# A change to a kernel

A Trainium2 kernel in raw Bass. Each change is traced through the code before it is run; then its result is given, and at the end why.

## The inputs

From the reference program:

~~~python
kernel_name = 'mk_prb_d1_jaxref_r8_7c9216'
~~~

The reference program's inputs, by name, type and shape:

~~~text
L0_attn_x: float32 [1, 2048, 256]
L0_attn_Wqkv: float32 [768, 256]
L0_attn_Wout: float32 [256, 256]
L0_ffn_gate_w: float32 [32, 256]
L0_ffn_w11: float32 [32, 128, 256]
L0_ffn_w33: float32 [32, 128, 256]
L0_ffn_w22: float32 [32, 256, 128]
L0_ffn_sw1: float32 [256, 256]
L0_ffn_sw2: float32 [256, 256]
L0_ffn_sw3: float32 [256, 256]
~~~

## The kernel

This version passes the check below. Parts that the changes do not touch are left out, as marked.

~~~python
from contextlib import ExitStack
import numpy as np
import concourse.bass as bass
from concourse import mybir
ALU = mybir.AluOpType
ACT = mybir.ActivationFunctionType
AX = mybir.AxisListType
F32 = mybir.dt.float32
BF16 = mybir.dt.bfloat16
I32 = mybir.dt.int32
U32 = mybir.dt.uint32
F16 = mybir.dt.float16
P = 128
T = 2048
NT = T // P
D = 256
DC = D // P
H = 16
DH = D // H
HG = 4
NG = H // HG
GW = HG * DH
E = 32
INTER = 128
G = 8
EG = E // G
TOPK_G = 4
TOPK = 6
ROUTE_SCALE = 2.5
EPS = 1e-5
SLOT_TILES = T * TOPK // P + E
SLOTS = SLOT_TILES * P
ATTN_SCALE = DH ** -0.5
TERMS = 6
KQ = TERMS * DH
KM = KQ + 3
CH = 512
NCH = T // CH
TPC = CH // P
QT4 = NT // 4
NB = 4
FT = 4
XR = 8
HOT = 4
XW = D + E
AHEAD = 4
TOKENS_FROM, TOKENS_TO = 8, 50
EXPERTS_AT = (1, NCH - 1)
PROJECT_FROM = 146
VW = 32
MASKED = -1e30
SATURATED = 16.6355
GONE = -1e30
SENTINEL = 1e38
PICKED = 2e38
C_QK, C_V, C_G, C_U, C_L = 0, 2 * D, 3 * D, 4 * D, 5 * D
C_END = C_L + E
EARLY, LATE = slice(0, QT4), slice(QT4, NT)
SPLIT = 3
SLOT_TERM = ((0, 0, 1, 1, 0, 2), (0, 1, 0, 1, 2, 0))
COLS = 2 * D // P
STORES = 2 * TERMS * 2
ROUTE_PIECES, SLOT_PIECES = 13, 14
def strips(g, c):
    return [("mx", g, c, t, j, p) for t in range(TPC * c, TPC * c + TPC) for j in range(HG // 2) for p in range(c + 1)]
def projections(tiles):
    order = [("oT", tiles[0])]
    for t in tiles:
        if t + 1 in tiles:
            order.append(("oT", t + 1))
        order.append(("oM", t))
    return order
def due(goals, at):
    upto = 0
    for (a0, n0), (a1, n1) in zip(goals, goals[1:]):
        if at > a0:
            upto = n0 + -(-(n1 - n0) * (min(at, a1) - a0) // (a1 - a0))
    return upto
def whole_order():
    key_blocks = [(g, c, kb) for g in range(NG) for c in range(NCH) for kb in range(TPC * (c + 1))]
    scores, score_goals = [], [(0, 0)]
    for c in range(1, NCH):
        scores += strips(0, c)
        score_goals.append((4 * (key_blocks.index((0, c, 0)) - 1), len(scores)))
    score_goals[-1] = (4 * (key_blocks.index((0, NCH - 1, 0)) - 1), len(scores))
    for g in range(1, NG):
        for c in range(NCH):
            scores += strips(g, c)
        score_goals.append((4 * (key_blocks.index((g, NCH - 1, 0)) - 2), len(scores)))
    tokens = [("tok", u) for u in range(NT // 2)]
    token_goals = [(0, 0), (4 * TOKENS_FROM, 0), (4 * TOKENS_TO, len(tokens))]
    ready = NT - TPC
    ends = projections(range(ready))
    end_goals = [(0, 0), (4 * PROJECT_FROM, 0), (4 * (len(key_blocks) - 1), len(ends))]
    chain = [("route", i) for i in range(ROUTE_PIECES)]
    chain += [("counts",), ("slots", 0), ("ranks",)] + [("slots", i) for i in range(1, 7)]
    chain += [("owner",)] + [("slots", i) for i in range(7, SLOT_PIECES)]
    order = []
    for step in strips(0, 0):
        order += [step, chain.pop(0)]
    opening = len(order)
    order += [("mc", 0, 0), ("mt", 0, 0)]
    fills = [[scores, score_goals, 0], [tokens, token_goals, 0], [ends, end_goals, 0]]
    later = []
    at = 0
    def some(everything=False):
        nonlocal at
        at += 1
        for fill in fills:
            steps, goals, done = fill
            upto = len(steps) if everything else max(done, due(goals, at))
            for step in steps[done:upto]:
                order.append(step)
                if step[0] == "mx" and step == strips(step[1], step[2])[-1]:
                    order.append(("mc", *step[1:3]))
                    later.append((at + 4, ("mt", *step[1:3])))
            fill[2] = upto
        for _ in range(2):
            if chain:
                order.append(chain.pop(0))
        for when, step in [x for x in later if x[0] <= at]:
            order.append(step)
            later.remove((when, step))
    def values(pending):
        order.append(("pv", *pending))
        if pending[2] == TPC * (pending[1] + 1) - 1:
            order.append(("oe", *pending[:2]))
            later.append((at + 4, ("ot", *pending[:2])))
            if pending[1] == NCH - 1:
                order.append(("v4", pending[0] + 1))
    pending = []
    for g, c, kb in key_blocks:
        if (g, c, kb) == (*EXPERTS_AT, 0):
            for block in pending:
                values(block)
            order.append(later.pop()[1])
            pending = []
            before = len(order)
        order.append(("st", g, c, kb, 0))
        some()
        order.append(("st", g, c, kb, 1))
        some()
        if len(pending) == 2:
            values(pending.pop(0))
        order.append(("st", g, c, kb, 2))
        some()
        order.append(("st", g, c, kb, 3))
        some()
        pending.append((g, c, kb))
    some(True)
    assert not later and not chain
    order += [("pv", *block) for block in pending] + [("oe", *pending[-1][:2]), ("ot", *pending[-1][:2])]
    return order[:opening], order[opening:before], order[before:] + projections(range(ready, NT))
def places(order, belongs):
    return {step: n for n, step in enumerate(step for step in order if belongs(step))}
def banks_in_turn(order):
    bank_of, last_in, free, n = {}, {}, [4, 5], 0
    for step in order:
        if step == ("slots", SLOT_PIECES - 1):
            free.insert(0, 7)
        elif for_scalar(step):
            b = free.pop(0)
            free.append(b)
            bank_of[step] = (b, last_in.get(b))
            last_in[b] = n
            n += 1
    return bank_of
def for_scalar(step):
    return step[0] == "st"
def for_vector(step):
    return step[0] in ("mx", "mt", "ot", "oT", "oM", "tok")
def parity(group):
    return group % 2
def layer(nc, x, wqkvT, sw1T, sw3T, gateT, sw2T, woutT, wexp, cos, sin, out):
    xn_dram = nc.dram_tensor("normed_rows", [T, XW], F32, kind="Internal").ap()
    term_rows = nc.dram_tensor("term_rows", [2, H, TERMS, DH, T], BF16, kind="Internal").ap()
    yg_dram = nc.dram_tensor("expert_rows", [SLOTS, D], F32, kind="Internal").ap()
    opening, early, late = whole_order()
    order = opening + early + late
    A_AT, D_AT = places(order, for_scalar), places(order, for_vector)
    A_BANK = banks_in_turn(order)
    PV_AT = places(order, lambda step: step[0] == "pv")
    OE_AT = places(order, lambda step: step[0] == "oe")
    MC_AT = places(order, lambda step: step[0] == "mc")
    with ExitStack() as ctx:
        def sb(name, shape, dt=F32):
            return ctx.enter_context(nc.sbuf_tensor(name, shape, dt))
        def sem(name):
            return ctx.enter_context(nc.semaphore(name))
        d_ring = [ctx.enter_context(nc.psum_tensor(f"vector_banks{i}", [P, 2, 512], F32)) for i in range(2)]
        bank = [d_ring[0][:, 0, :], d_ring[0][:, 1, :], d_ring[1][:, 0, :], d_ring[1][:, 1, :]]
        bank += [ctx.enter_context(nc.psum_tensor(f"bank{i}", [P, 512], F32)) for i in range(4, 8)]
        pv_bank, gu_bank = bank[6], bank[7]
        def carve(region, words):
            at = 0
            def take(shape, dt=F32):
                nonlocal at
# ... lines 198 to 211 left out
        QW = HG * T // 2
        EARLY_WORDS = 15360
        first_words = sb("at_first", [P, EARLY_WORDS])
        at_first = carve(first_words, EARLY_WORDS)
        before = carve(turned[:, 2 * QW:3 * QW], QW)
# ... lines 217 to 221 left out
        res = sb("res", [P, NT, D])
# ... lines 223 to 230 left out
        identb = sb("identb", [P, P], BF16)
# ... lines 232 to 259 left out
        lo_hot = [counting([P, TOPK, P], F16) for b in range(HOT)]
        hi_hot = [counting([P, TOPK, P], F16) for b in range(HOT)]
        row_i = routing([P, P], I32)
        count_from_0 = counting([P, P], F16)
        count_from_1 = counting([P, P], F16)
        token_i = routing([P, NT], I32)
        token = counting([P, NT])
        hi_i = routing([P, NT, TOPK], U32)
        hi = counting([P, NT, TOPK])
        lo1 = counting([P, NT, TOPK])
# ... lines 270 to 276 left out
        ends = sb("ends", [P, E])
# ... lines 278 to 284 left out
        slot_i = sb("slot_i", [P, NT, TOPK], U32)
        tok_i = sb("tok_i", [P, SLOT_TILES], U32)
        slot_w = sb("slot_w", [P, SLOT_TILES])
        tok_sum = sb("tok_sum", [P, SLOT_TILES])
        QK = turned[:, :].bitcast(BF16)
        def q_turned(rows, j, q0, w):
            return QK[rows, j * T + q0:j * T + q0 + w]
        def k_turned(par, rows, j, k0, w):
            at = (1 + par) * HG * T + j * T + k0
            return QK[rows, at:at + w]
        def term_bank(t, kind):
            at = 7 if kind else {NT - 2: 5, NT - 1: 4}.get(t, 0)
            return bank[at][:, 0:SPLIT * P].bitcast(BF16).rearrange("p (n a w) -> p n a w", a=2, w=P)
        V4 = sb("V4", [P, NT, HG, VW])
        more_probs = first_words[:, 0:2 * 2 * CH]
        PT = [half[:, i * 2 * CH:(i + 1) * 2 * CH].rearrange("p (h q) -> p h q", q=CH)
              for half, i in ((probs, 0), (probs, 1), (probs, 2), (probs, 3), (more_probs, 0), (more_probs, 1))]
        mask_q = sb("mask_q", [P, P], BF16)
        mask_k = sb("mask_k", [P, P], BF16)
        mpart = sb("mpart", [P, TPC, HG, NCH])
        mneg = sb("mneg", [P, TPC * HG])
        mrem = sb("mrem", [P, TPC * HG])
        mcat = sb("mcat", [P, TPC * HG, 3], BF16)
        oT = sb("oT", [P, CH])
        rden = sb("rden", [P, TPC, HG])
        wt = xn_all[:, 0:NB * 3, :].rearrange("p (b a) d -> p b (a d)", b=NB)
        wt_flat = xn_all[:, 0:NB * 3, :].rearrange("p a d -> p (a d)")
        xg = ffn([P, XR, XW])
        otT = [ffn([P, DC, P]) for b in range(2)]
        xgT = [ffn_probs([P, DC, P]) for b in range(2)]
        eth = [ffn_probs([P, INTER]) for b in range(2)]
        em = [ffn_probs([P, INTER]) for b in range(2)]
        eh = [ffn_probs([P, INTER]) for b in range(2)]
        ehT = [ffn_probs([P, P]) for b in range(2)]
        ysb = [ffn_probs([P, FT, D]) for b in range(2)]
        names = """x_in w_in tables_in w2_in xn_stored ident_made counts_made
            var_ready root_ready scales_ready xn_ready qk_ready xT_psum xT_ready proj_done rope_done proj_read act_ready hm_ready hT_psum hT_ready
            shared_done shared_added terms_made terms_turned terms_read terms_stored ones_made ones_in
            sig_exp pick_ready counted counts_read ranked ranks_read owner_ready owner_psum owner_row_ready plan_ready slots_ready
            routed weights_stored hot_made tok_ready slot_w_made
            vector_bank_full vector_bank_read scalar_bank_full scalar_bank_read
            v4_ready mcat_ready pv_done o_read
            exp_x_psum exp_x_ready gu_done gate_ready exp_h_ready exp_hT_psum exp_hT_ready y_done y_read weights_in written""".split()
        s = {n: sem(n) for n in names}
        rows_in = [sem(f"rows_in{b}") for b in range(XR)]
        q_in = [sem(f"q_in{c}") for c in range(NCH)]
        k_in = [[sem(f"k_in{b}_{c}") for c in range(NCH)] for b in range(2)]
        y_stored = [sem(f"y_stored{b}") for b in range(2)]
        combined = [sem(f"combined{b}") for b in range(AHEAD)]
        block = ctx.enter_context(nc.Block())
        @block.sync
        def _(sp):
            def load_x(tiles):
                sp.dma_start(res[:, tiles, :], x[tiles.start * P:tiles.stop * P, :].rearrange("(t p) d -> p t d", p=P)
                             ).then_inc(s["x_in"], 16)
# ... lines 340 to 350 left out
            sp.dma_start(QK[KQ:KM, HG * T:2 * HG * T].rearrange("p (a n) -> p a n", n=P),
                         onesb[0:KM - KQ, :].unsqueeze(1).to_broadcast([KM - KQ, HG * T // P, P])).then_inc(s["ones_made"], 16)
            def load_terms(kind, g, c):
                at, arrived = (0, q_in[c]) if kind == 0 else ((1 + parity(g)) * HG * T, k_in[parity(g)][c])
                sp.dma_start(QK[0:KQ, at:at + HG * T].rearrange("p (h q) -> p h q", q=T)[:, :, c * CH:(c + 1) * CH],
                             term_rows[kind, g * HG:(g + 1) * HG, :, :, c * CH:(c + 1) * CH].rearrange("h s d t -> (s d) h t")
                             ).then_inc(arrived, 16)
            def store_weights(quarter):
                sp.wait_ge(s["routed"], quarter + 1)
                rows = xn_dram[quarter * QT4 * P:(quarter + 1) * QT4 * P, :].rearrange("(t p) d -> p t d", p=P)
                sp.dma_start(rows[:, :, D:XW], wgt[:, quarter * QT4:(quarter + 1) * QT4, :]).then_inc(s["weights_stored"], 16)
            def used(g, c):
                sp.wait_ge(s["scalar_bank_full"], A_AT["st", g, c, TPC * (c + 1) - 1, HG - 1] + 1)
            for quarter in range(4):
                sp.wait_ge(s["xn_ready"], QT4 * (quarter + 1))
                rows = xn_dram[quarter * QT4 * P:(quarter + 1) * QT4 * P, :].rearrange("(t p) d -> p t d", p=P)
                sp.dma_start(rows[:, :, 0:D], xn_all[:, quarter * QT4:(quarter + 1) * QT4, :]).then_inc(s["xn_stored"], 16)
                if quarter:
                    store_weights(quarter - 1)
# ... lines 370 to 376 left out
                for kind in range(2):
                    load_terms(kind, 0, quarter)
            def load(e, b, first=False):
                if not first:
                    end = sp.value_load(ends_row[0:1, bass.ds(e - NB, 1)], min_val=1, max_val=SLOT_TILES + 1)
                if not first or b:
                    sp.wait_ge(s["weights_in"], 16 * e)
                if not first:
                    sp.wait_ge(s["y_done"], end)
                    e = sp.snap(e, min_val=0, max_val=E - 1)
                sp.dma_start(wt[:, b, :], wexp[bass.ds(e, 1), :, :].rearrange("e p n -> (e p) n")).then_inc(s["weights_in"], 16)
            sp.wait_ge(s["shared_added"], NT)
            for c in range(NCH):
                load_terms(1, 1, c)
            sp.wait_ge(s["ones_made"], 16)
            sp.dma_start(QK[KQ:KM, 2 * HG * T:3 * HG * T], QK[KQ:KM, HG * T:2 * HG * T]).then_inc(s["ones_in"], 16)
            store_weights(3)
            sp.wait_ge(s["plan_ready"], 1)
            sp.wait_ge(s["xn_stored"], 16 * 4)
            for b in range(NB):
                load(b, b, True)
# ... lines 398 to 413 left out
                used(2, c)
                load_terms(0, 3, c)
            for t in range(NT):
                sp.wait_ge(s["vector_bank_read"], D_AT["oM", t] + 1)
                sp.dma_start(out[t * P:(t + 1) * P, :], res[:, t, :]).then_inc(s["written"], 16)
            sp.wait_ge(s["written"], 16 * NT)
        @block.gpsimd
        def _(gp):
            gp.memset(V4[:, :, :, :], 0.0)
            gp.memset(ident[:, :], 0.0)
            gp.memset(identb[:, :], 0.0)
            gp.memset(mask_q[:, :], 0.0)
            gp.memset(mask_k[:, :], 0.0)
            gp.memset(triu[:, :], 1.0)
            gp.memset(onesb[:, :], 1.0)
            gp.memset(ones_e[:, :], 1.0)
            gp.memset(gx[:, :, G:], SENTINEL)
            gp.memset(ex[:, :, E:], SENTINEL)
            gp.iota(tile_i[:, :], [[0, 1]], base=0, channel_multiplier=P)
            gp.iota(row_i[:, :], [[1, P]], base=0, channel_multiplier=0)
            gp.iota(token_i[:, :], [[P, NT]], base=0, channel_multiplier=1)
            gp.drain()
            gp.tensor_copy(count_from_0[:, :], row_i[:, :])
            gp.tensor_copy(token[:, :], token_i[:, :])
            gp.drain()
            gp.tensor_scalar(count_from_1[:, :], count_from_0[:, :], 1.0, None, ALU.add)
            gp.drain()
            gp.memset(V4[:, :, :, DH:DH + 1], 1.0)
            for m in (ident, identb):
                gp.affine_select(out=m[:, :], in_=m[:, :], compare_op=ALU.not_equal, fill=1.0, base=0,
                                 pattern=[[-1, P]], channel_multiplier=1)
            gp.affine_select(out=mask_q[:, :], in_=mask_q[:, :], compare_op=ALU.is_ge, fill=MASKED, base=0,
                             pattern=[[-1, P]], channel_multiplier=1)
            gp.affine_select(out=mask_k[:, :], in_=mask_k[:, :], compare_op=ALU.is_ge, fill=MASKED, base=0,
                             pattern=[[1, P]], channel_multiplier=-1)
            gp.affine_select(out=triu[:, :], in_=triu[:, :], compare_op=ALU.is_gt, fill=0.0, base=0,
                             pattern=[[1, P]], channel_multiplier=-1)
            gp.tensor_copy(tile_at[:, :], tile_i[:, :]).then_inc(s["ident_made"], 1)
            def split_terms(t, b):
                gp.wait_ge(s["qk_ready"], t + 1)
                if t >= 2:
                    gp.wait_ge(s["terms_turned"], 2 * (t - 1))
                gp.tensor_copy(split[b][:, 0, :], qk[b][:, :])
                gp.drain()
                gp.tensor_tensor(left[:, :], qk[b][:, :], split[b][:, 0, :], ALU.subtract)
                gp.drain()
                gp.tensor_copy(split[b][:, 1, :], left[:, :])
                gp.drain()
                gp.tensor_tensor(split[b][:, 2, :], left[:, :], split[b][:, 1, :], ALU.subtract).then_inc(s["terms_made"], 1)
                gp.drain()
            def gated_up(t, b):
                gp.wait_ge(s["hm_ready"], t + 1)
                if t >= 2:
                    gp.wait_ge(s["hT_psum"], t - 1)
                gp.tensor_tensor(hb[b][:, :], hm[b][:, :], u1[b][:, :], ALU.mult).then_inc(s["act_ready"], 1)
                gp.drain()
            for t in range(NT - 1):
                split_terms(t, t % 2)
                gated_up(t, t % 2)
            gated_up(NT - 1, (NT - 1) % 2)
            split_terms(NT - 1, (NT - 1) % 2)
            gp.wait_ge(s["slots_ready"], 1)
            for t in range(NT):
                if t >= HOT:
                    gp.wait_ge(s["vector_bank_full"], D_AT["tok", (t - HOT) // 2] + 1)
                for j in range(TOPK):
                    gp.tensor_scalar(lo_hot[t % HOT][:, j, :], count_from_1[:, :], lo1[:, t, j:j + 1], None, ALU.is_equal)
                    last = gp.tensor_scalar(hi_hot[t % HOT][:, j, :], count_from_0[:, :], hi[:, t, j:j + 1],
                                            token[:, t:t + 1], ALU.is_equal, ALU.mult)
                last.then_inc(s["hot_made"], 1)
            gp.wait_ge(s["xn_stored"], 16 * 4)
            gp.wait_ge(s["weights_stored"], 16 * 4)
            gp.wait_ge(s["tok_ready"], 1)
            gp.wait_ge(s["plan_ready"], 1)
            def take_weights(n):
                e = gp.value_load(owner_row[0:1, n:n + 1], min_val=0, max_val=E - 1)
                gp.wait_ge(rows_in[n % XR], 16 * (n // XR + 1))
                gp.tensor_copy(slot_w[:, n:n + 1], xg[:, n % XR, bass.ds(D + e, 1)]).then_inc(s["slot_w_made"], 1)
            for n in range(SLOT_TILES):
                if n >= XR:
                    gp.wait_ge(s["exp_x_psum"], n - XR + 1)
                    gp.wait_ge(s["slot_w_made"], n - XR + 1)
                gp.indirect_dma_start(xg[:, n % XR, :], None, xn_dram,
                                      bass.IndirectOffsetOnAxis(ap=tok_i[:, n:n + 1], axis=0)).then_inc(rows_in[n % XR], 16)
                if n >= 3:
                    take_weights(n - 3)
            for n in range(SLOT_TILES - 3, SLOT_TILES):
                take_weights(n)
            for h in range(2):
                gp.wait_ge(y_stored[h], 16 * (SLOT_TILES // (2 * FT)))
            gp.wait_ge(s["shared_added"], NT)
            def combine(tiles):
                for j in range(TOPK):
                    for t in tiles:
                        if t >= AHEAD or j:
                            gp.wait_ge(combined[t % AHEAD], 16 * (TOPK * (t // AHEAD) + j))
                        gp.indirect_dma_start(res[:, t, :], None, yg_dram,
                                              bass.IndirectOffsetOnAxis(ap=slot_i[:, t, j:j + 1], axis=0),
                                              compute_op=ALU.add).then_inc(combined[t % AHEAD], 16)
            for tiles in range(0, NT, AHEAD):
                combine(range(tiles, tiles + AHEAD))
        @block.scalar
        def _(act):
            A = nc.scalar.activation
            def copy(dst, src):
                return A(dst, src, ACT.Copy)
            def norm(t):
                A(xn_all[:, t, :], res[:, t, :], ACT.Identity, bias=shift[:, t:t + 1], scale=rstd[:, t:t + 1]
                  ).then_inc(s["xn_ready"], 1)
            def row_turned(t, b, early=False):
                act.wait_ge(s["xT_psum"], t + 1)
                if not early:
                    act.wait_ge(s["proj_done"], t - 1)
                copy(xT[b][:, :, :], bank[0][:, 0:D].rearrange("p (c n) -> p c n", n=P)).then_inc(s["xT_ready"], 1)
            def proj_read(t, b, early=False):
                act.wait_ge(s["proj_done"], t + 1)
                if not early:
                    act.wait_ge(s["act_ready"], t - 1)
                A(th[b][:, :], bank[3 + b][:, D:2 * D], ACT.Tanh, scale=0.5)
                A(g1[b][:, :], bank[3 + b][:, D:2 * D], ACT.Copy, scale=0.5)
                copy(v_all[:, bass.ds(t, 1), :].rearrange("p a n -> p (a n)"), bank[3 + b][:, 0:D])
                copy(u1[b][:, :], bank[5][:, 0:D])
                copy(logit[:, bass.ds(t, 1), :].rearrange("p a n -> p (a n)"), bank[5][:, D:D + E]).then_inc(s["proj_read"], 1)
            def hidden_turned(t, b, early=False):
                act.wait_ge(s["hT_psum"], t + 1)
                if not early:
                    act.wait_ge(s["shared_done"], t - 1)
                copy(hT[b][:, :, :], bank[7][:, 0:D].rearrange("p (c n) -> p c n", n=P)).then_inc(s["hT_ready"], 1)
            def terms_turned(t, kind):
                act.wait_ge(s["terms_turned"], 2 * t + (1 if kind else 2))
                if t >= 2 * QT4:
                    act.wait_ge(s["terms_stored"], 16 * STORES * (t // QT4 - 1))
                copy(staged[t // QT4 % 2][:, :, 2 * kind:2 * kind + 2, t % QT4 * P:(t % QT4 + 1) * P],
                     term_bank(t, kind)).then_inc(s["terms_read"], 1)
            def gate_exp(quarter):
                act.drain()
                A(sig[:, bass.ds(QT4 * quarter, QT4), :], logit[:, bass.ds(QT4 * quarter, QT4), :], ACT.Exp,
                  scale=-1.0).then_inc(s["sig_exp"], 1)
# ... lines 552 to 580 left out
            def take_v(group):
                copy(V4[:, :, :, 0:DH], v_all[:, :, group * GW:(group + 1) * GW].rearrange("p t (h d) -> p t h d", d=DH)
                     ).then_inc(s["v4_ready"], 1)
            def attend(steps, pvs, score_steps):
                for step in steps:
                    n = A_AT.get(step)
                    if step[0] == "pv":
                        pvs += 1
                    elif step[0] == "oe":
                        _, g, c = step
                        act.wait_ge(s["pv_done"], pvs)
                        before_it = [x for x in OE_AT if OE_AT[x] == OE_AT[step] - 1]
                        if before_it:
                            act.wait_ge(s["vector_bank_full"], D_AT["ot", before_it[0][1], before_it[0][2]] + 1)
                        copy(oT[:, :], pv_bank[:, :]).then_inc(s["o_read"], 1)
                    elif step[0] == "st":
                        _, g, c, kb, h = step
                        width = min(CH, CH - (kb - TPC * c) * P)
                        v = score_steps
                        score_steps += 1
                        act.wait_ge(s["scalar_bank_full"], n + 1)
                        if pvs >= 2:
                            act.wait_ge(s["pv_done"], pvs - (h >= 2))
                        A(PT[v // 2 % 6][:, v % 2, 0:width], bank[A_BANK[step][0]][:, 0:width], ACT.Exp).then_inc(s["scalar_bank_read"], 1)
                    elif step[0] == "v4":
                        act.wait_ge(s["pv_done"], pvs)
                        take_v(step[1])
                return pvs, score_steps
            take_v(0)
            pvs, score_steps = attend(early, 0, 0)
            def gate(n):
                act.wait_ge(s["gu_done"], n + 1)
                if n >= 2:
                    act.wait_ge(s["exp_h_ready"], n - 1)
                A(eth[n % 2][:, :], bank[2 + n % 2][:, 0:INTER], ACT.Tanh, scale=0.5).then_inc(s["gate_ready"], 1)
            def turn(n):
                act.wait_ge(s["exp_hT_psum"], n + 1)
                if n >= 2:
                    act.wait_ge(s["y_done"], n)
                copy(ehT[n % 2][:, :], bank[4 + n % 2][:, 0:P]).then_inc(s["exp_hT_ready"], 1)
            def keep_y(n):
                h = n // FT % 2
                act.wait_ge(s["y_done"], n + 2)
                if n % FT == 0 and n >= 2 * FT:
                    act.wait_ge(y_stored[h], 16 * (n // (2 * FT)))
                copy(ysb[h][:, n % FT, :], bank[6 + n % 2][:, 0:D]).then_inc(s["y_read"], 1)
                if n % FT == FT - 1:
                    act.wait_ge(s["y_read"], n + 1)
                    act.dma_start(yg_dram[(n - FT + 1) * P:(n + 1) * P, :].rearrange("(a p) d -> p a d", p=P),
                                  ysb[h][:, :, :]).then_inc(y_stored[h], 16)
# ... lines 631 to 641 left out
        def _(dve):
            V = nc.vector
            def rope(t, b):
# ... lines 645 to 648 left out
                def heads(a):
                    return a.rearrange("p (c h d) -> p c h d", c=2, d=DH)
# ... lines 651 to 657 left out
                dve.drain()
                V.tensor_tensor(qk[b][:, :], rope_c[:, :], rope_s[:, :], ALU.add).then_inc(s["qk_ready"], 1)
            def shared_act(t, b, early):
                dve.wait_ge(s["proj_read"], t + 1)
                if not early:
                    dve.wait_ge(s["act_ready"], t - 1)
                V.scalar_tensor_tensor(out=hm[b][:, :], in0=th[b][:, :], scalar=1.0, in1=g1[b][:, :],
                                       op0=ALU.add, op1=ALU.mult).then_inc(s["hm_ready"], 1)
                dve.drain()
            def shared_add(t):
                dve.wait_ge(s["shared_done"], t + 1)
                row = res[:, bass.ds(t, 1), :].rearrange("p a n -> p (a n)")
                V.tensor_tensor(row, row, bank[6][:, 0:D], ALU.add).then_inc(s["shared_added"], 1)
            def statistics(tiles, part):
                dve.wait_ge(s["x_in"], 16 * part)
# ... lines 673 to 677 left out
                dve.drain()
                V.tensor_scalar(var[:, tiles], mv[:, tiles, 1], EPS, None, ALU.add).then_inc(s["var_ready"], 1)
                dve.wait_ge(s["root_ready"], part)
                V.reciprocal(rstd[:, tiles], root[:, tiles])
# ... lines 682 to 690 left out
                V.scalar_tensor_tensor(out=shift[:, tiles], in0=mv[:, tiles, 0], scalar=-1.0, in1=rstd[:, tiles],
                                       op0=ALU.mult, op1=ALU.mult).then_inc(s["scales_ready"], 1)
            def route(quarter):
                tiles = slice(QT4 * quarter, QT4 * (quarter + 1))
# ... lines 695 to 810 left out
                V.tensor_scalar(ends_row[0:1, :], ends[0:1, :], 1.0 / P, 1.0, ALU.mult, ALU.add).then_inc(s["plan_ready"], 1)
            slot_steps = find_slots()
            def attend(steps):
                for step in steps:
# ... lines 815 to 826 left out
                    elif step[0] == "mc":
# ... lines 828 to 837 left out
                        dve.drain()
                        V.tensor_tensor(mcat[:, :, 2], mrem[:, :], mcat[:, :, 1], ALU.subtract).then_inc(s["mcat_ready"], 1)
                    elif step[0] == "mt":
                        _, g, c = step
                        dve.wait_ge(s["vector_bank_full"], n + 1)
                        V.tensor_copy(QK[KQ:KM, 0:HG * T].rearrange("p (h q) -> p h q", q=T)[:, :, c * CH:(c + 1) * CH],
                                      ring[KQ:KM, :, :].rearrange("p a b -> p (a b)").bitcast(BF16).rearrange("p (h q) -> p h q", q=CH)
                                      ).then_inc(s["vector_bank_read"], 1)
                    elif step[0] == "oT":
                        t = step[1]
                        dve.wait_ge(s["vector_bank_full"], n + 1)
                        V.tensor_copy(otT[t % 2][:, :, :], ring[:, 0, 0:D].rearrange("p (c n) -> p c n", n=P)
                                      ).then_inc(s["vector_bank_read"], 1)
                    elif step[0] == "oM":
                        t = step[1]
                        dve.wait_ge(s["vector_bank_full"], n + 1)
                        dve.wait_ge(combined[t % TPC], 16 * TOPK * (t // TPC + 1))
                        V.tensor_tensor(res[:, t, :], res[:, t, :], ring[:, 0, 0:D], ALU.add).then_inc(s["vector_bank_read"], 1)
                    elif step[0] == "ot":
                        _, g, c = step
                        dve.wait_ge(s["vector_bank_full"], n + 1)
                        o4 = ring[:, 0, :].rearrange("p (t h v) -> p t h v", t=TPC, h=HG)
                        V.reciprocal(rden[:, :, :], o4[:, :, :, DH])
                        dve.drain()
                        V.tensor_tensor(o_all[:, TPC * c:TPC * (c + 1), g * GW:(g + 1) * GW].rearrange("p t (h d) -> p t h d", d=DH),
                                        o4[:, :, :, 0:DH], rden[:, :, :].unsqueeze(3).to_broadcast([P, TPC, HG, DH]),
                                        ALU.mult).then_inc(s["vector_bank_read"], 1)
                    elif step[0] == "tok":
                        u = step[1]
                        dve.wait_ge(s["vector_bank_full"], n + 1)
                        dve.drain()
                        if u == 0:
                            V.tensor_copy(tok_sum[:, :], ring[:, 0, 0:SLOT_TILES]).then_inc(s["vector_bank_read"], 1)
                        else:
                            V.tensor_tensor(tok_sum[:, :], tok_sum[:, :], ring[:, 0, 0:SLOT_TILES], ALU.add).then_inc(s["vector_bank_read"], 1)
                        if u == NT // 2 - 1:
                            dve.drain()
                            V.tensor_copy(tok_i[:, :], tok_sum[:, :]).then_inc(s["tok_ready"], 1)
            attend(opening)
            shared_add(NT - 1)
            attend(early)
            assert next(routing_steps, "over") == "over" and next(slot_steps, "over") == "over"
            def rows(n):
                dve.wait_ge(s["exp_x_psum"], n + 1)
                if n >= 2:
                    dve.wait_ge(s["gu_done"], n - 1)
                V.tensor_copy(xgT[n % 2][:, :, :], bank[n % 2][:, 0:D].rearrange("p (c n) -> p c n", n=P)).then_inc(s["exp_x_ready"], 1)
            def gated(n):
                dve.wait_ge(s["gate_ready"], n + 1)
                if n >= 2:
                    dve.wait_ge(s["exp_hT_psum"], n - 1)
                V.scalar_tensor_tensor(out=em[n % 2][:, :], in0=eth[n % 2][:, :], scalar=1.0, in1=bank[2 + n % 2][:, 0:INTER],
                                       op0=ALU.add, op1=ALU.mult)
                dve.wait_ge(s["slot_w_made"], n + 1)
                dve.drain()
                V.scalar_tensor_tensor(out=eh[n % 2][:, :], in0=em[n % 2][:, :], scalar=slot_w[:, n:n + 1],
                                       in1=bank[2 + n % 2][:, INTER:2 * INTER],
                                       op0=ALU.mult, op1=ALU.mult).then_inc(s["exp_h_ready"], 1)
            for n in range(SLOT_TILES + 1):
                if n < SLOT_TILES:
# ... lines 898 to 902 left out
        def _(pe):
            mm = nc.tensor.matmul
            def turn(dst, src, eye):
                return nc.tensor.transpose(dst, src, eye)
            def turn_row(t, first=False):
                pe.wait_ge(s["xn_ready"], t + 1)
                if not first:
                    pe.wait_ge(s["xT_ready"], t)
                for c in range(DC):
                    last = turn(bank[0][:, c * P:(c + 1) * P], xn_all[:, t, c * P:(c + 1) * P], ident[:, :])
                last.then_inc(s["xT_psum"], 1)
            def proj(t, b, first=False, early=False):
                pe.wait_ge(s["xT_ready"], t + 1)
                if not early:
# ... lines 917 to 925 left out
                last.then_inc(s["proj_done"], 1)
            def turn_hidden(t, b, first=False):
                pe.wait_ge(s["act_ready"], t + 1)
                if not first:
                    pe.wait_ge(s["hT_ready"], t)
                for c in range(DC):
                    last = turn(bank[7][:, c * P:(c + 1) * P], hb[b][:, c * P:(c + 1) * P], ident[:, :])
                last.then_inc(s["hT_psum"], 1)
            def shared_down(t, b, first=False):
                pe.wait_ge(s["hT_ready"], t + 1)
                if not first:
                    pe.wait_ge(s["shared_added"], t)
                for c in range(DC):
                    last = mm(bank[6][:, 0:D], hT[b][:, c, :], sw2[:, c, :], start=c == 0, stop=c == DC - 1)
                last.then_inc(s["shared_done"], 1)
# ... lines 941 to 974 left out
            def weights(k):
                if k not in expert_of:
                    expert_of[k] = pe.value_load(owner_row[0:1, k:k + 1])
                return expert_of[k]
            def attend(steps):
                for step in steps:
# ... lines 981 to 1007 left out
                    elif step[0] == "mt":
                        _, g, c = step
                        pe.wait_ge(s["mcat_ready"], MC_AT["mc", g, c] + 1)
                        for j in range(HG):
                            for t in range(TPC):
                                k = j % 2 * TPC + t
                                last = turn(ring[KQ:KM, j // 2, :].bitcast(BF16)[:, k * P:(k + 1) * P],
                                            mcat[:, t * HG + j, :], identb[:, :])
                        last.then_inc(full, 1)
                    elif step[0] == "st":
                        _, g, c, kb, h = step
                        off = max(0, kb - TPC * c) * P
                        if kb == 0 and h == 0:
                            pe.wait_ge(s["vector_bank_read"], D_AT["mt", g, c] + 1)
                            if c == 0 and g == 0:
                                pe.wait_ge(s["ones_made"], 16)
                            if c == 0 and g == 1:
                                pe.wait_ge(s["ones_in"], 16)
                        diag = kb >= TPC * c
                        last = mm(ring[:, 0:CH - off], k_turned(parity(g), slice(0, KM), h, kb * P, P),
                                  q_turned(slice(0, KM), h, c * CH + off, CH - off), start=True, stop=not diag)
                        if diag:
                            last = mm(ring[:, 0:P], identb[:, :], mask_k[:, :], start=False, stop=True)
                        last.then_inc(full, 1)
                    elif step[0] == "pv":
                        _, g, c, kb = step
                        off = max(0, kb - TPC * c) * P
                        v = PV_AT[step]
                        if kb == 0 and c == 0:
                            pe.wait_ge(s["v4_ready"], g + 1)
                        if v == 0:
                            pe.wait_ge(s["shared_added"], NT)
                        if kb == 0 and v:
                            pe.wait_ge(s["o_read"], OE_AT["oe", g, c])
                        pe.wait_ge(s["scalar_bank_read"], A_AT["st", g, c, kb, HG - 1] + 1)
                        for h in range(HG):
                            last = mm(pv_bank[VW * h:VW * (h + 1), off:CH], V4[:, kb, h, :],
                                      PT[(2 * v + h // 2) % 6][:, h % 2, 0:CH - off],
                                      start=kb == 0, stop=kb == TPC * (c + 1) - 1, skip_group_check=True)
                        last.then_inc(s["pv_done"], 1)
                    elif step[0] == "ot":
                        _, g, c = step
                        pe.wait_ge(s["o_read"], OE_AT["oe", g, c] + 1)
                        for t in range(TPC):
                            last = turn(ring[:, 0, t * P:(t + 1) * P], oT[:, t * P:(t + 1) * P], ident[:, :])
                        last.then_inc(full, 1)
                    elif step[0] == "oT":
                        t = step[1]
                        pe.wait_ge(s["vector_bank_read"], D_AT["ot", NG - 1, t // TPC] + 1)
                        for c in range(DC):
                            last = turn(ring[:, 0, c * P:(c + 1) * P], o_all[:, t, c * P:(c + 1) * P], ident[:, :])
                        last.then_inc(full, 1)
                    elif step[0] == "oM":
                        t = step[1]
                        pe.wait_ge(s["vector_bank_read"], D_AT["oT", t] + 1)
                        for c in range(DC):
                            last = mm(ring[:, 0, 0:D], otT[t % 2][:, c, :], wout[:, c, :], start=c == 0, stop=c == DC - 1)
                        last.then_inc(full, 1)
                    elif step[0] == "tok":
                        u = step[1]
                        for t in (2 * u, 2 * u + 1):
                            pe.wait_ge(s["hot_made"], t + 1)
                            for j in range(TOPK):
                                last = mm(ring[:, 0, 0:SLOT_TILES], lo_hot[t % HOT][:, j, :], hi_hot[t % HOT][:, j, :],
# ... lines 1072 to 1087 left out
                    elif step[0] == "owner":
                        pe.wait_ge(s["ranks_read"], 1)
                        pe.wait_ge(s["owner_ready"], 1)
                        mm(gu_bank[0:1, 256:256 + P], owner[:, 0:1], ident[:, :], start=True, stop=True).then_inc(s["owner_psum"], 1)
            pe.wait_ge(s["rope_done"], NT)
            pe.wait_ge(s["proj_read"], NT)
# ... lines 1094 to 1099 left out
            attend(early)
            pe.wait_ge(s["vector_bank_read"], 1 + max(D_AT[step] for step in early if step in D_AT))
            pe.wait_ge(s["scalar_bank_read"], 1 + max(A_AT[step] for step in early if step in A_AT))
            pe.wait_ge(s["o_read"], 1 + max(OE_AT[step] for step in early if step in OE_AT))
            pe.wait_ge(s["tok_ready"], 1)
            pe.wait_ge(s["plan_ready"], 1)
            def rows(n):
                pe.wait_ge(rows_in[n % XR], 16 * (n // XR + 1))
                for c in range(DC):
                    last = turn(bank[n % 2][:, c * P:(c + 1) * P], xg[:, n % XR, c * P:(c + 1) * P], ident[:, :])
                last.then_inc(s["exp_x_psum"], 1)
            def gate_up(n):
                e = weights(n)
                pe.wait_ge(s["exp_x_ready"], n + 1)
                pe.wait_ge(s["weights_in"], (e & (E - 1)) * 16 + 16)
                at = e % NB * (3 * D)
                for c in range(DC):
                    last = mm(bank[2 + n % 2][:, 0:2 * INTER], xgT[n % 2][:, c, :], wt_flat[:, bass.ds(at + c * D, D)],
                              start=c == 0, stop=c == DC - 1)
                last.then_inc(s["gu_done"], 1)
            def hidden(n):
                pe.wait_ge(s["exp_h_ready"], n + 1)
                turn(bank[4 + n % 2][:, 0:P], eh[n % 2][:, :], ident[:, :]).then_inc(s["exp_hT_psum"], 1)
            def down(n):
                at = weights(n) % NB * (3 * D)
                pe.wait_ge(s["exp_hT_ready"], n + 1)
                if n >= 2:
                    pe.wait_ge(s["y_read"], n - 1)
                mm(bank[6 + n % 2][:, 0:D], ehT[n % 2][:, :], wt_flat[:, bass.ds(at + 2 * D, D)],
                   start=True, stop=True).then_inc(s["y_done"], 1)
            pe.sem_inc(s["y_done"], 1)
            for n in range(SLOT_TILES + 3):
# ... lines 1132 to 1141 left out
def rope_tables():
    inv = (np.float32(1.0) / np.float32(10000.0) ** (np.arange(0, DH, 2, dtype=np.float32) / np.float32(DH))).astype(np.float32)
    ang = np.outer(np.arange(T, dtype=np.float32), inv).astype(np.float32)
    ang = np.concatenate([ang, ang], axis=1).astype(np.float64)
    sign = np.where(np.arange(DH) % 2 == 0, -1.0, 1.0)
    c, n = np.cos(ang), np.sin(ang) * sign
    return (np.concatenate([c * ATTN_SCALE, c], 1).astype(np.float32),
            np.concatenate([n * ATTN_SCALE, n], 1).astype(np.float32))
def kernel(L0_attn_x, L0_attn_Wqkv, L0_attn_Wout, L0_ffn_gate_w, L0_ffn_w11, L0_ffn_w33, L0_ffn_w22,
# ... lines 1151 to 1153 left out
    def lay(a):
        return np.ascontiguousarray(a)
# ... lines 1156 to 1171 left out
    args = [nc.dram_tensor(n, a.shape, mybir.dt.from_np(a.dtype), kind="ExternalInput").ap() for n, a in arrays.items()]
    out = nc.dram_tensor("out", [T, D], F32, kind="ExternalOutput").ap()
# ... lines 1174 to 1177 left out
~~~

## The check

Each version is built for the chip and then run in the instruction-level simulator with its race detector on. The run must end, and the outputs must be finite and agree with the reference within bounds. A version can fail by a data race, a semaphore race, a deadlock, NaN or inf, wrong values, a read of memory that it has not written, or a refusal by the build. The simulator fills memory that was never written with NaN and refuses most reads of bytes that still belong to an earlier tile. The race detector takes semaphore waits and drains, with what follows from them, as order. Queue order serves between TensorE's matmuls and transposes, except in the row-tile case below; on another engine it does not order a compute instruction's write after an earlier compute instruction's read, whatever the distance. It also counts as data races, when nothing orders them, two engines on one PSUM bank and 32-partition quadrant, reads included; two matmuls from different row tiles of one tiling mode into one bank and quadrant; and two Pool instructions in which different Q7 cores both read or both write the same 16 partitions, the cores being counted from each operand's start partition. A wait on an engine's compute instruction covers its earlier compute instructions. Most reads of SBUF or PSUM bytes last written under another tensor's name are refused, padding included.

## Change 1, to the kernel above

~~~diff
--- before.py
+++ after.py
@@ -44,7 +44,10 @@
 HOT = 4
 XW = D + E
 AHEAD = 4
-TOKENS_FROM, TOKENS_TO = 8, 50
+TOKENS_FROM, TOKENS_TO = 5, 51
+HOT_FROM, HOT_TO = 1, 46
+ROWS_FROM, ROWS_TO = 57, 62
+SUMS_FROM, SUMS_TO = 66, 136
 EXPERTS_AT = (1, NCH - 1)
 PROJECT_FROM = 146
 VW = 32
@@ -92,6 +95,12 @@
     ready = NT - TPC
     ends = projections(range(ready))
     end_goals = [(0, 0), (4 * PROJECT_FROM, 0), (4 * (len(key_blocks) - 1), len(ends))]
+    hots = [("hot", t, j) for t in range(NT) for j in range(TOPK)]
+    hot_goals = [(0, 0), (4 * HOT_FROM, 0), (4 * HOT_TO, len(hots))]
+    first_rows = [("rows", n) for n in range(XR)]
+    row_goals = [(0, 0), (4 * ROWS_FROM, 0), (4 * ROWS_TO, XR)]
+    sums = [("sum", t, j) for t4 in range(0, NT, AHEAD) for j in range(TOPK) for t in range(t4, t4 + AHEAD)]
+    sum_goals = [(0, 0), (4 * SUMS_FROM, 0), (4 * SUMS_TO, len(sums))]
     chain = [("route", i) for i in range(ROUTE_PIECES)]
     chain += [("counts",), ("slots", 0), ("ranks",)] + [("slots", i) for i in range(1, 7)]
     chain += [("owner",)] + [("slots", i) for i in range(7, SLOT_PIECES)]
@@ -100,7 +109,8 @@
         order += [step, chain.pop(0)]
     opening = len(order)
     order += [("mc", 0, 0), ("mt", 0, 0)]
-    fills = [[scores, score_goals, 0], [tokens, token_goals, 0], [ends, end_goals, 0]]
+    fills = [[scores, score_goals, 0], [tokens, token_goals, 0], [ends, end_goals, 0],
+             [hots, hot_goals, 0], [first_rows, row_goals, 0], [sums, sum_goals, 0]]
     later = []
     at = 0
     def some(everything=False):
@@ -139,12 +149,16 @@
         order.append(("st", g, c, kb, 0))
         some()
         order.append(("st", g, c, kb, 1))
+        if kb >= TPC * c:
+            order.append(("mk", g, c, kb, 0))
         some()
         if len(pending) == 2:
             values(pending.pop(0))
         order.append(("st", g, c, kb, 2))
         some()
         order.append(("st", g, c, kb, 3))
+        if kb >= TPC * c:
+            order.append(("mk", g, c, kb, 1))
         some()
         pending.append((g, c, kb))
     some(True)
@@ -182,6 +196,7 @@
     PV_AT = places(order, lambda step: step[0] == "pv")
     OE_AT = places(order, lambda step: step[0] == "oe")
     MC_AT = places(order, lambda step: step[0] == "mc")
+    MK_AT = places(order, lambda step: step[0] == "mk")
     with ExitStack() as ctx:
         def sb(name, shape, dt=F32):
             return ctx.enter_context(nc.sbuf_tensor(name, shape, dt))
@@ -300,7 +315,6 @@
         PT = [half[:, i * 2 * CH:(i + 1) * 2 * CH].rearrange("p (h q) -> p h q", q=CH)
               for half, i in ((probs, 0), (probs, 1), (probs, 2), (probs, 3), (more_probs, 0), (more_probs, 1))]
         mask_q = sb("mask_q", [P, P], BF16)
-        mask_k = sb("mask_k", [P, P], BF16)
         mpart = sb("mpart", [P, TPC, HG, NCH])
         mneg = sb("mneg", [P, TPC * HG])
         mrem = sb("mrem", [P, TPC * HG])
@@ -323,7 +337,7 @@
             sig_exp pick_ready counted counts_read ranked ranks_read owner_ready owner_psum owner_row_ready plan_ready slots_ready
             routed weights_stored hot_made tok_ready slot_w_made
             vector_bank_full vector_bank_read scalar_bank_full scalar_bank_read
-            v4_ready mcat_ready pv_done o_read
+            masked v4_ready mcat_ready pv_done o_read
             exp_x_psum exp_x_ready gu_done gate_ready exp_h_ready exp_hT_psum exp_hT_ready y_done y_read weights_in written""".split()
         s = {n: sem(n) for n in names}
         rows_in = [sem(f"rows_in{b}") for b in range(XR)]
@@ -423,7 +437,6 @@
             gp.memset(ident[:, :], 0.0)
             gp.memset(identb[:, :], 0.0)
             gp.memset(mask_q[:, :], 0.0)
-            gp.memset(mask_k[:, :], 0.0)
             gp.memset(triu[:, :], 1.0)
             gp.memset(onesb[:, :], 1.0)
             gp.memset(ones_e[:, :], 1.0)
@@ -444,8 +457,6 @@
                                  pattern=[[-1, P]], channel_multiplier=1)
             gp.affine_select(out=mask_q[:, :], in_=mask_q[:, :], compare_op=ALU.is_ge, fill=MASKED, base=0,
                              pattern=[[-1, P]], channel_multiplier=1)
-            gp.affine_select(out=mask_k[:, :], in_=mask_k[:, :], compare_op=ALU.is_ge, fill=MASKED, base=0,
-                             pattern=[[1, P]], channel_multiplier=-1)
             gp.affine_select(out=triu[:, :], in_=triu[:, :], compare_op=ALU.is_gt, fill=0.0, base=0,
                              pattern=[[1, P]], channel_multiplier=-1)
             gp.tensor_copy(tile_at[:, :], tile_i[:, :]).then_inc(s["ident_made"], 1)
@@ -472,19 +483,44 @@
                 gated_up(t, t % 2)
             gated_up(NT - 1, (NT - 1) % 2)
             split_terms(NT - 1, (NT - 1) % 2)
-            gp.wait_ge(s["slots_ready"], 1)
-            for t in range(NT):
-                if t >= HOT:
-                    gp.wait_ge(s["vector_bank_full"], D_AT["tok", (t - HOT) // 2] + 1)
-                for j in range(TOPK):
-                    gp.tensor_scalar(lo_hot[t % HOT][:, j, :], count_from_1[:, :], lo1[:, t, j:j + 1], None, ALU.is_equal)
-                    last = gp.tensor_scalar(hi_hot[t % HOT][:, j, :], count_from_0[:, :], hi[:, t, j:j + 1],
-                                            token[:, t:t + 1], ALU.is_equal, ALU.mult)
-                last.then_inc(s["hot_made"], 1)
-            gp.wait_ge(s["xn_stored"], 16 * 4)
-            gp.wait_ge(s["weights_stored"], 16 * 4)
-            gp.wait_ge(s["tok_ready"], 1)
-            gp.wait_ge(s["plan_ready"], 1)
+            def fetch_rows(n):
+                gp.indirect_dma_start(xg[:, n % XR, :], None, xn_dram,
+                                      bass.IndirectOffsetOnAxis(ap=tok_i[:, n:n + 1], axis=0)).then_inc(rows_in[n % XR], 16)
+            def attend(steps):
+                for step in steps:
+                    if step[0] == "hot":
+                        _, t, j = step
+                        if t == 0 and j == 0:
+                            gp.wait_ge(s["slots_ready"], 1)
+                        if t >= HOT and j == 0:
+                            gp.wait_ge(s["vector_bank_full"], D_AT["tok", (t - HOT) // 2] + 1)
+                        gp.tensor_scalar(lo_hot[t % HOT][:, j, :], count_from_1[:, :], lo1[:, t, j:j + 1], None, ALU.is_equal)
+                        last = gp.tensor_scalar(hi_hot[t % HOT][:, j, :], count_from_0[:, :], hi[:, t, j:j + 1],
+                                                token[:, t:t + 1], ALU.is_equal, ALU.mult)
+                        if j == TOPK - 1:
+                            last.then_inc(s["hot_made"], 1)
+                    elif step[0] == "mk":
+                        _, g, c, kb, j = step
+                        gp.wait_ge(s["scalar_bank_read"], A_AT["st", g, c, kb, 2 * j + 1] + 1)
+                        tile = PT[(2 * PV_AT["pv", g, c, kb] + j) % 6][:, :, 0:P]
+                        gp.affine_select(out=tile, in_=tile, compare_op=ALU.is_ge, fill=0.0, base=0,
+                                         pattern=[[0, 2], [1, P]], channel_multiplier=-1).then_inc(s["masked"], 1)
+                    elif step[0] == "rows":
+                        n = step[1]
+                        if n == 0:
+                            gp.wait_ge(s["xn_stored"], 16 * 4)
+                            gp.wait_ge(s["weights_stored"], 16 * 4)
+                            gp.wait_ge(s["tok_ready"], 1)
+                            gp.wait_ge(s["plan_ready"], 1)
+                        fetch_rows(n)
+                    elif step[0] == "sum":
+                        _, t, j = step
+                        if t >= AHEAD or j:
+                            gp.wait_ge(combined[t % AHEAD], 16 * (TOPK * (t // AHEAD) + j))
+                        gp.indirect_dma_start(res[:, t, :], None, yg_dram,
+                                              bass.IndirectOffsetOnAxis(ap=slot_i[:, t, j:j + 1], axis=0),
+                                              compute_op=ALU.add).then_inc(combined[t % AHEAD], 16)
+            attend(early)
             def take_weights(n):
                 e = gp.value_load(owner_row[0:1, n:n + 1], min_val=0, max_val=E - 1)
                 gp.wait_ge(rows_in[n % XR], 16 * (n // XR + 1))
@@ -493,8 +529,7 @@
                 if n >= XR:
                     gp.wait_ge(s["exp_x_psum"], n - XR + 1)
                     gp.wait_ge(s["slot_w_made"], n - XR + 1)
-                gp.indirect_dma_start(xg[:, n % XR, :], None, xn_dram,
-                                      bass.IndirectOffsetOnAxis(ap=tok_i[:, n:n + 1], axis=0)).then_inc(rows_in[n % XR], 16)
+                    fetch_rows(n)
                 if n >= 3:
                     take_weights(n - 3)
             for n in range(SLOT_TILES - 3, SLOT_TILES):
@@ -502,16 +537,7 @@
             for h in range(2):
                 gp.wait_ge(y_stored[h], 16 * (SLOT_TILES // (2 * FT)))
             gp.wait_ge(s["shared_added"], NT)
-            def combine(tiles):
-                for j in range(TOPK):
-                    for t in tiles:
-                        if t >= AHEAD or j:
-                            gp.wait_ge(combined[t % AHEAD], 16 * (TOPK * (t // AHEAD) + j))
-                        gp.indirect_dma_start(res[:, t, :], None, yg_dram,
-                                              bass.IndirectOffsetOnAxis(ap=slot_i[:, t, j:j + 1], axis=0),
-                                              compute_op=ALU.add).then_inc(combined[t % AHEAD], 16)
-            for tiles in range(0, NT, AHEAD):
-                combine(range(tiles, tiles + AHEAD))
+            attend(late)
         @block.scalar
         def _(act):
             A = nc.scalar.activation
@@ -1023,11 +1049,8 @@
                                 pe.wait_ge(s["ones_made"], 16)
                             if c == 0 and g == 1:
                                 pe.wait_ge(s["ones_in"], 16)
-                        diag = kb >= TPC * c
                         last = mm(ring[:, 0:CH - off], k_turned(parity(g), slice(0, KM), h, kb * P, P),
-                                  q_turned(slice(0, KM), h, c * CH + off, CH - off), start=True, stop=not diag)
-                        if diag:
-                            last = mm(ring[:, 0:P], identb[:, :], mask_k[:, :], start=False, stop=True)
+                                  q_turned(slice(0, KM), h, c * CH + off, CH - off), start=True, stop=True)
                         last.then_inc(full, 1)
                     elif step[0] == "pv":
                         _, g, c, kb = step
@@ -1040,6 +1063,8 @@
                         if kb == 0 and v:
                             pe.wait_ge(s["o_read"], OE_AT["oe", g, c])
                         pe.wait_ge(s["scalar_bank_read"], A_AT["st", g, c, kb, HG - 1] + 1)
+                        if kb >= TPC * c:
+                            pe.wait_ge(s["masked"], MK_AT["mk", g, c, kb, 1] + 1)
                         for h in range(HG):
                             last = mm(pv_bank[VW * h:VW * (h + 1), off:CH], V4[:, kb, h, :],
                                       PT[(2 * v + h // 2) % 6][:, h % 2, 0:CH - off],
~~~

### Trace

1. The hunks, in order.
 - Constants: `TOKENS_FROM, TOKENS_TO` go from 8, 50 to 5, 51. `HOT_FROM, HOT_TO = 1, 46`, `ROWS_*` and `SUMS_*` are new.
 - `whole_order`: new fills `hots` (96), `first_rows` (8) and `sums` (96), placed after scores, tokens and ends. New `mk` steps follow `st` 1 and `st` 3 of each diagonal block.
 - `MK_AT` numbers the `mk` steps.
 - `mask_k`, its memset and its select go away. Semaphore `masked` is added.
 - Pool: the hot loop, the first `XR` row fetches and the combine loops become steps of `attend(early)` and `attend(late)`. `mk` does an `affine_select` on `PT`.
 - PE `st`: the mask matmul goes and `stop=True`. `pv` waits for `masked` on diagonal blocks.

2. Is the new select right in value? `PT` holds keys on partitions, and a diagonal block's first P columns are queries from the same 128 rows. With `pattern=[[0, 2], [1, P]]` and `channel_multiplier=-1` the tested value is q - p. It is kept where q >= p and becomes 0.0 elsewhere, in both head planes. The removed `mask_k` select had the same pattern and multiplier, with MASKED added before the exponential. The causal triangle agrees. A large future score would be exponentiated before it is discarded. The printed lines set no bound on it.

3. Who touches `PT`, and in what order? ScalarE writes it with `.then_inc(s["scalar_bank_read"], 1)`. `mk` waits `A_AT["st", g, c, kb, 2 * j + 1] + 1`, which covers the writes of heads 2j and 2j+1. Slot check: `st` uses `v // 2 % 6` with v = 4·block + h, so heads 0 and 1 of block v lie in `2*v % 6` and heads 2 and 3 in `(2*v + 1) % 6`. `mk` uses `2 * PV_AT + j`, which matches as long as `pv` and `st` visit the blocks in one order, and they do. PE then waits `masked` at `MK_AT[..., 1] + 1`, and ScalarE reuses the slot behind `pv_done` once `pvs >= 2`, and at block 3's heads 0 and 1 behind `scalar_bank_full`. The chain closes through semaphores. SBUF operands only, so the Trainium skill's ban on Pool touching PSUM is not met.

4. Removed PE mask matmul: `stop=True` closes a single-matmul group that has `start=True`. The bank is filled over `0:CH - off`, and ScalarE reads `width` equal to that. Nothing unwritten is read.

5. Now Pool runs in list order, where earlier the hot loop, after `slots_ready`, waited only for `tok` steps. Can the new order block Pool behind something that itself needs Pool? Every `some()` adds one to `at`, and one call follows each `st`. So block k (from 0) has `at` 4k+1 to 4k+4. Group 0 has c=0 at 1–16 (four diagonal blocks), c=1 at 17–48, with kb 4 to 7 diagonal at 33–48.

6. First trip: `hot 0 0` appears at `at` = 5, since ceil(96·1/180) = 1, and waits `slots_ready`. The chain has 13 + 3 + 6 + 1 + 7 = 30 pieces. Eight leave in the opening (4 tiles × 2 × 1), and 22 leave at two per call, so the last is at `at` = 11. Before then PE meets `pv` of kb 0 (after `at` 10), whose two `mk` steps stand ahead of `hot 0 0` in the list. `pv` of kb 1, whose `mk` is behind it, comes after `at` 14. Pool's stall there is released by steps that do not need it. The slot pieces themselves (`find_slots`) are partly left out.

7. Next, `tok`. Token steps come from `(20, 0)` to `(204, 8)`: `tok u` enters when ceil(8·(at-20)/184) reaches u+1, that is at `at` = 21 + 23u. PE on `tok u` does `pe.wait_ge(s["hot_made"], t + 1)` for t = 2u and 2u+1, so it needs hot index 12u + 11. That index enters when ceil(96·(at-4)/180) reaches 12u + 12.
 - u=0: tok at 21. Hot 11 needs 96x > 1980, x = 21, so `at` = 25. Pool's steps between 21 and 25 include no `mk`, because blocks at 17–32 are off the diagonal. `hot` with t < HOT waits for no `tok`. PE stands still until Pool gets there, then goes on.
 - u=1: tok at 44, since 8·24/184 = 1.04 gives 2, while at 43 the value is exactly 1. Hot 23 needs 96x > 4140, x = 44, so `at` = 48.

8. What lies between 44 and 48 in Pool's list? These calls belong to kb 7 of c=1, `at` 45–48, a diagonal block (`kb >= TPC * c`, 7 >= 4). List order there:
 - at 44: `tok 1`, and hots up to ceil(96·40/180) = 22, indices 0–21;
 - `st (0,1,7,0)`, at 45: ceil(96·41/180) = 22, none new;
 - `st (0,1,7,1)`, then `("mk", 0, 1, 7, 0)`, before the call that makes `at` 46;
 - at 46: index 22;
 - at 48: index 23, which is `hot 3 5`, the one that increments `hot_made` to 4.

9. Could Pool slip past that `mk`? It executes `gp.wait_ge(s["scalar_bank_read"], A_AT["st", 0, 1, 7, 1] + 1)` on its own in-order stream. That count needs ScalarE's exponential of `st (0,1,7,1)`. ScalarE first waits `scalar_bank_full` at n + 1, which only PE's matmul of that `st` raises. PE's matmul of that `st` stands after `tok 1` in the same list, and PE attends to `early` in order. PE at `tok 1` waits `hot_made` >= 4 for t = 3, and Pool has given only 3 (tiles 0 to 2 end at index 17).

10. So the cycle is PE `tok 1` → Pool `hot 3 5` → Pool `mk (0,1,7,0)` → ScalarE `st (0,1,7,1)` → PE `st (0,1,7,1)` → PE `tok 1`. Is any other source of `hot_made` printed? Only `last.then_inc(s["hot_made"], 1)` at `j == TOPK - 1`. Left-out PE lines in `attend` lie in other branches or after the `tok` waits, and the `hot_made` wait is printed. The previous version lacked the cycle because Pool held no wait on score steps.

11. Remaining places, briefly. `hot` tile 4 enters at `at` = 50 and waits `tok 0`, which entered at 21, so that reuse is ordered. `rows` start past `at` 228, after the last `tok` at 182; xg's wait lines move with them to n = 0. `sums` past 264 are in `late`, if the expert break at (1, 3, 0) stands there: group 0 holds 4+8+12+16 = 40 blocks and group 1 adds 24, so it is at 64 blocks, `at` 256. Then `y_stored` and `shared_added` waits precede `attend(late)`. These close.

12. Weighing: values, slots and the `PT` ordering hold. The circular wait at `tok 1` does not depend on timing, since each link is an in-order stream or a semaphore with one producer, and it is met early in attention, before any output is written. The forecast is that the run stops there in a deadlock.

Verdict before the run: it deadlocks (chance of passing: 4 in 100).

### Result

The version deadlocked.

~~~text
DeadlockException: Deadlock detected!
simulate(): machine quiescent with 31 timeline(s) still parked — deadlock:
  core 0 I-11380: parked on SemWait { wait: SyncWait { sync_type: semaphore, id: 142, ant_name: Some("hot_made"), wait_mode: sem_ge_imm, wait_value: Some(4), wait_reg: None }, receive_overhead_ns: 29 }
  core 0 I-212: parked on SemWait { wait: SyncWait { sync_type: semaphore, id: 147, ant_name: Some("scalar_bank_full"), wait_mode: sem_ge_imm, wait_value: Some(48), wait_reg: None }, receive_overhead_ns: 0 }
  core 0 I-4721: parked on SemWait { wait: SyncWait { sync_type: semaphore, id: 147, ant_name: Some("scalar_bank_full"), wait_mode: sem_ge_imm, wait_value: Some(45), wait_reg: None }, receive_overhead_ns: 4 }
  core 0 I-711: parked on SemWait { wait: SyncWait { sync_type: semaphore, id: 148, ant_name: Some("scalar_bank_read"), wait_mode: sem_ge_imm, wait_value: Some(46), wait_reg: None }, receive_overhead_ns: 35 }
[cut]
~~~

## Trying a fix

Steps 7 to 10 found it. PE's `tok 1` is parked on `hot_made` 4 and Pool's `mk (0,1,7,0)` on `scalar_bank_read` 46. ScalarE is already parked on `scalar_bank_full` 45, head 0; 48 matches `used(0, 1)`. `tok 3` and `tok 6` precede their hots across `mk` steps likewise.

~~~diff
--- before.py
+++ after.py
@@ -45,5 +45,5 @@
 XW = D + E
 AHEAD = 4
-TOKENS_FROM, TOKENS_TO = 5, 51
+TOKENS_FROM, TOKENS_TO = 7, 53
 HOT_FROM, HOT_TO = 1, 46
 ROWS_FROM, ROWS_TO = 57, 62
~~~

`tok u` now enters at 29 + 23u: 29, 52, 75, 98, 121, 144, 167, 190. Its last hot enters at 25, 48, 70, 93, 115, 138, 160, 183, always earlier. Hot tile 2u + 4 enters from 50 on, at 162 for u = 5, after the `tok` it waits for. `rows` start after 228. Every printed hot and token wait then points backward. A left-out lifetime of a region, or a second fault in the masks or late sums, remains the risk. Chance of passing: 85 in 100.

The patched version passed the check.

The run confirms that moving the token window ends the deadlock; the patched version was not run on a chip. The patch cures the fault and keeps every part of the change but its token window. It gives up early tokens: `tok 1` moves from 44 to 52 and `tok 7` from 182 to 190. Tying 48 to `used(0, 1)` guesses at a left-out call. Not every printed hot wait is shown to point backward: `hot 0 0` enters at 5 and waits `slots_ready`, whose producer is not printed, while the chain's slot pieces run on until 11. By step 6 that stall closes no ring, because what PE needs from Pool before the last piece stands ahead of `hot 0 0`. `HOT_TO` is another place to mend, untested. The `tok 3` and `tok 6` orders were not tested apart.

## Why change 1 failed

The rule is code arithmetic: engines obey their lists in order, so a wait on a step listed later can close a ring. Before the change the `hot_made` wait was safe, because Pool's hot loop held no wait on scores. A chip would likely hang too (not run): the Trainium skill's page on debugging hangs lists unsatisfiable semaphore waits as a usual cause.

The trace in hindsight. Steps 7 to 10 decided it, and their places hold on a recount. ScalarE stops one score earlier than the pair step 10 names, which is the same ring, since `tok 1` precedes both scores.

One claim in step 10 is false, though the verdict does not rest on it: the left-out PE lines do not all "lie in other branches or after the `tok` waits", because some open the PE loop body right after `for step in steps:`, ahead of every branch, and could have held a wait. The message's `hot_made` wait settles that doubt. Step 6 leaves the slot pieces partly unseen; the failing run got past them. The patched version's pass supports the select in steps 2 and 3 in the simulator only.

To carry over. When work that ran freely on one engine is put into a shared step list among steps that wait on other engines, compute each consumer's place and its last producer's place. Every producer must stand ahead of its consumer, or no wait that the producer's engine must pass to reach it may lead back to that consumer.
